# A change to a kernel

A Trainium2 kernel in raw Bass. Each change is traced through the code before it is run; then its result is given, and at the end why.

## The inputs

The reference program's inputs, by name, type and shape:

~~~text
L0_attn_z: float32 [4, 512, 128]
L0_attn_Wqkv: float32 [128, 384]
L0_attn_Wout: float32 [128, 128]
L0_ffn_centroids: float32 [8, 128]
L0_ffn_Wp: float32 [128, 128]
L0_ffn_bp: float32 [128]
L0_ffn_W1: float32 [8, 128, 512]
L0_ffn_b1: float32 [8, 512]
L0_ffn_W2: float32 [8, 512, 128]
L0_ffn_b2: float32 [8, 128]
L1_attn_Wq: float32 [128, 128]
L1_attn_bq: float32 [128]
L1_attn_Wk: float32 [128, 8]
L1_attn_bk: float32 [8]
L1_attn_Wv: float32 [128, 8]
L1_attn_bv: float32 [8]
L1_attn_Wo: float32 [128, 128]
L1_attn_bo: float32 [128]
L1_ffn_w_gate: float32 [352, 128]
L1_ffn_w_up: float32 [352, 128]
L1_ffn_w_down: float32 [128, 352]
~~~

## The kernel

This version passes the check below. Parts that the changes do not touch are left out, as marked.

~~~python
from contextlib import ExitStack
import concourse.bass as bass
import numpy as np
from concourse import mybir
F32 = mybir.dt.float32
BF16 = mybir.dt.bfloat16
F32R = mybir.dt.float32r
I32 = mybir.dt.int32
ALU = mybir.AluOpType
ACT = mybir.ActivationFunctionType
AX = mybir.AxisListType
P = 128
B, T, D = 4, 512, 128
NB = T // P
NT = B * NB
H, DK = 16, 8
HG = 4
G = H // HG
VW = 32
E, F, FC = 8, 512, 4
HALVES = 2
TH = NT // HALVES
NTL = 2 * TH + E - 1
XG, YB = 4, 3
I = 352
BLK = 16
TERMS = 6
SR = TERMS * DK
MR = SR
KR = P
SCALE = float(DK) ** -0.5
NEG = -1e30
EPS_LN = 1e-5
MAX_NORM, EPS_BALL, CLIP = 0.95, 1e-7, 0.99
S_BANK = (0, 2)
ST_BANK = (4, 5)
O_BANK = 6
M_BANK = 7
S_UNITS = [(3, (0, 1)), (3, (2, 3)), (2, (0, 1)), (2, (2, 3)), (1, (0, 1, 2, 3)), (0, (0, 1, 2, 3))]
NS = len(S_UNITS)
KB_AT = {0: (0, 512), 1: (512, 384), 3: (896, 128), 2: (1024, 256)}
PW = 1280
NV = 2 * HG + HG // 2
ALONE = 2 * NS
def warm(layer, s, g):
    return s == 0 and (layer == 0 or g >= 2)
# ... lines 47 to 72 left out
            def scores(*units):
                return [(n, s, g, u) for u in units for n in ("S",) + ("WARM",) * warm(layer, s, g) if s < B]
            def turned_scores(*units):
                return [("ST", s - 1, g, u) for u in units if 1 <= s <= B]
            def between(v):
                return [(n, b, k, 0) for n, b, k in misc[v] if 0 <= b < B]
# ... lines 79 to 88 left out
ROUTING = ["LN", "NORM", "XT", "XH", "SQ", "DOT", "R0", "R1", "RA", "RB", "R2", "R3", "R4", "CNT", "RANK", "POS"]
def routing_order(b):
    return [(n, b, 0, 0) for n in ROUTING]
def pairs(name, b, n, tile=0):
    return (name, b, n, tile)
def experts_order():
    rounds = []
    last = HALVES * NTL
    for k in range(-2, last + 1):
# ... lines 98 to 102 left out
        if 0 <= k + 1 < last:
            o.append(("H", k + 1, 0, 0))
        if 0 <= k < last:
            o.append(("HT", k, 0, 0))
        if k >= 1:
            o.append(("Y", k - 1, 0, 0))
        n = k + 2 + XG
        late = [NTL + 2 * (n - NTL - 2), NTL + 2 * (n - NTL - 2) + 1] if NTL + 2 <= n < NTL + 4 else []
        if n < last and not NTL <= n < NTL + XG:
            late = [n]
        o += [("XG", m, 0, 0) for m in late]
        rounds.append(o)
    return rounds
LONE = 6
def fp4_order():
    pairs = NB // 2
    def hidden(m):
        b, t = m // pairs, 2 * (m % pairs)
        if 2 * m < LONE:
            return [("GU", b, t, 0), ("HH", b, t, 0), ("GU", b, t + 1, 0), ("HH", b, t + 1, 0)], []
        return [("GU", b, t, 0), ("GU", b, t + 1, 0)], [("HH", b, t, 0), ("HH", b, t + 1, 0)]
    def rest(m):
        b, k = m // pairs, m % pairs
        return [("HT", b, 2 * k, 0), ("HT", b, 2 * k + 1, 0), ("DN", b, k, 0)]
    o = [("XT", 0, 0, 0), ("LN", 1, 0, 0)] + hidden(0)[0]
    for m in range(B * pairs):
        b, k = m // pairs, m % pairs
        if k == pairs - 1 and b + 1 < B:
            o.append(("XT", b + 1, 0, 0))
            if b and b + 2 < B:
                o.append(("LN", b + 2, 0, 0))
        made, read = hidden(m + 1) if m + 1 < B * pairs else ([], [])
        if k == 0 and b < 2:
            o += [(n, b + 1, 0, 0) for n in ("NORM", "QX")]
        o += made + [("QH", b, k, 0)]
        o += read
        if m > 1:
            o.append(("DA", (m - 2) // pairs, (m - 2) % pairs, 0))
        if m:
            o += rest(m - 1)
        if k == pairs - 1 and b + 2 < B:
            o += [(n, b + 2, 0, 0) for n in (("NORM", "QX") if b else ("LN",))]
    m = B * pairs - 1
    return o + rest(m) + [("DA", n // pairs, n % pairs, 0) for n in (m - 1, m)]
def merged(one, two):
    at = [((i + 0.5) / len(one), 0, i) for i in range(len(one))] + [((i + 0.5) / len(two), 1, i) for i in range(len(two))]
    return [(one, two)[w][i] for _, w, i in sorted(at)]
def network_order():
    def of(stage, steps):
        return [(stage, *step) for step in steps]
    def upto(steps, mark):
        at = steps.index(mark)
        return steps[:at], steps[at:]
    def setup(*names):
        return [("SETUP", n, 0, 0, 0) for n in names]
    (first0, steps0), (first1, steps1) = attention_order(0), attention_order(1)
    o = of("A0", first0[:1]) + setup("QKCOLS") + of("A0", first0[1:2]) + setup("CLEAR")
    before, after = upto(of("A0", first0[2:]), ("A0", "LN", 1, 0, 0))
    o += before + setup("ROWS", "COLS", "CENT", "CENTP", "CENTT", "CNORM") + after + setup("ONES", "LOAD")
    o += of("A0", steps0[0]) + setup("BROWS") + merged(of("A0", steps0[1]), [("SETUP", "LOADE", e, 0, 0) for e in range(E)])
    def flat(lists):
        return [step for r in lists for step in r]
    route = [of("M", routing_order(b)) for b in range(B)]
    scatter, gather = ([[("M", *pairs(n, b, m)) for m in range(2 * NB)] for b in range(B)] for n in ("SCAT", "GATH"))
    weights = [("SETUP", "WS", e, 0, 0) for e in range(E)]
    zeros = [("SETUP", "FILL", n, 0, 0) for n in range(HALVES * NTL)]
    first, rest = upto(of("A0", steps0[2]), ("A0", "WO", 0, 0, 0))
    o += merged(first, zeros[:NTL]) + rest[:1]
    last, rest3 = upto(of("A0", steps0[3]), ("A0", "S", 3, 3, 0))
# ... lines 172 to 179 left out
    def put(r, *steps):
        with_round[r] += of("M", steps)
# ... lines 182 to 220 left out
def network(nc, z, wqkv, wout, cent, wp, bp, w1, b1, w2, b2, wq, bq, wk, bk, wv, bv, wo, bo,
            wg, wu, wd, rope_q, rope_k, pick, out):
    ctx = ExitStack()
    with ctx:
        def sb(name, shape, dt=F32):
            return ctx.enter_context(nc.sbuf_tensor(name, shape, dt))
        def sem(name):
            return ctx.enter_context(nc.semaphore(name))
        ps = ctx.enter_context(nc.psum_tensor("ps", [P, 8, 512], F32))
# ... lines 230 to 238 left out
        ident = sb("ident", [P, P])
        identb = sb("identb", [P, P], BF16)
        fixed = sb("fixed", [P, 3])
# ... lines 242 to 299 left out
        earlier = sb("earlier", [P, P], BF16)
# ... lines 301 to 333 left out
        qs = sb("qs", [P, 3, 2, 48])
        w2f = w2_sb[:].rearrange("p e c n -> p (e c n)")
        gs = w2f[:, 0:2 * I].rearrange("p (s c) -> p s c", s=2)
        hh = w2f[:, 2 * I:6 * I].rearrange("p (s t c) -> p s t c", s=2, t=2)
        hq = w2f[:, 6 * I:(6 + NB) * I].rearrange("p (t c) -> p t c", t=NB)
        stf = stA_all[:].rearrange("p c h t -> p (c h t)").bitcast(F32)
        tmp_h = stf[:, 0:8 * I].rearrange("p (m s c) -> p m s c", m=2, s=2)
# ... lines 341 to 344 left out
        dst = nc.dram_tensor("stack_scratch", [B, 2, TERMS, D, T], BF16).ap()
        w1i = nc.dram_tensor("w1_scratch", [E, P, F], F32).ap()
        xs_d = [nc.dram_tensor(f"pairs_scratch{hf}", [NTL * P, D], F32).ap() for hf in range(HALVES)]
        ys_d = [nc.dram_tensor(f"outs_scratch{hf}", [NTL * P, D], F32).ap() for hf in range(HALVES)]
        dmx = nc.dram_tensor("max_scratch", [B, G, 3, HG, T], BF16).ap()
# ... lines 350 to 358 left out
        M = {n: sem(n + "_m") for n in "xsplit wsplit wupper xnT xh xhT sq dot roots r_a r_b cnt rank rkd pos xtt h ge ht hT y yb acc".split()}
        R = {n: sem(n + "_r") for n in "xs xq hb xnT gu si hh hq ht hqT dn done".split()}
# ... lines 361 to 371 left out
        def link(eng, ins):
            which, s = ("dve", dve_seq) if eng is nc.vector else ("pool", pool_seq)
            cnt[which] += 1
            ins.then_inc(s, 1)
            eng.wait_ge(s, cnt[which])
        N = {n: sem(n) for n in ("stat", "norm", "rstd", "xt")}
        both = ("xnT q k v qhi khi qrest krest qmid kmid split vraw va store "
                "sc maxd mt negm mpart st ex pv oTs ot on ont onTs wo xdone").split()
        rotary = "qs ks qf kf qsum ksum kacc kparts rotq rotk bias".split()
        A = []
# ... lines 382 to 384 left out
        def stored(layer, i):
            return mstore[i % 2], 16 * (layer * B * G // 2 + i // 2 + 1)
        loads = {n: [sem(f"{n}{g}") for g in range(G)] for n in ("loadA", "loadB", "mload")}
        STORES = (6, 3)
        NLA = (2, 1)
        def loaded(layer, b):
            return 16 * (NLA[0] * B * layer + NLA[layer] * (b + 1))
        def attention_sync(sp, layer, name, b, g, u):
# ... lines 393 to 400 left out
            elif name == "SPLITK":
                if layer == 0:
                    sp.wait_ge(a["split"], 2 * b + 2)
                    for g0, g1, w in ((0, 3, 0), (3, 5, 1), (5, 6, 2)):
                        sp.dma_start(dst[b, 1, g0:g1].rearrange("g p t -> p g t"),
                                     part[:, 1, w:w + 1, :].broadcast_to([P, g1 - g0, T])).then_inc(a["store"], 16)
            elif name in ("LOADA", "LOADB"):
                st, ld, used, per = (stA, "loadA", "sc", NS) if name == "LOADA" else (stB, "loadB", "st", NV)
# ... lines 409 to 428 left out
        def score_pair(layer, n):
            return S_BANK[0 if layer and n <= ALONE else n % 2]
        def attention_tensor(pe, take, layer, name, b, g, u):
            a = A[layer]
            i = b * G + g
            if name == "S":
# ... lines 435 to 450 left out
                for m, j in enumerate(heads):
# ... lines 452 to 455 left out
                    if m % per == per - 1:
                        diagonal = ps[:, bank, 0:per * w].rearrange("p (h k) -> p h k", k=w)[:, :, w - P:w]
                        last = pe.matmul(diagonal, identb[:], mask_qk[:].unsqueeze(1).broadcast_to([P, per, P]),
                                         start=False, stop=True)
                last.then_inc(a["sc"], 1)
            elif name == "ST":
                n = i * NV + u
# ... lines 463 to 469 left out
                if n >= 2:
                    pe.wait_ge(a["ex"], n - 1)
                bank = ps[:, ST_BANK[n % 2], :]
                todo = ([(u // 2, 0, 0)], [(u // 2, 1, 0), (u // 2, 3, 384)])[u % 2] if u < 2 * HG else [
# ... lines 474 to 487 left out
            elif name == "PV":
                pe.wait_ge(a["ex"], (i + 1) * NV)
                if i == 0 and layer == 0:
                    pe.wait_ge(made, MADE)
# ... lines 492 to 508 left out
            elif name == "XT":
                pe.wait_ge(N["norm"], 2 * B * layer + b + 1)
                take(a["xnT"], b + 1)
                for t in range(NB):
                    last = pe.transpose(misc[:, t * P:(t + 1) * P], xn[:, t, :], ident[:])
                last.then_inc(N["xt"], 1)
            elif name in ("Q", "QS", "K", "KS"):
                if b == 0 and layer == 0:
# ... lines 517 to 522 left out
                m = w.shape[1]
                pe.matmul(misc[0:m, :], w[:], xnT[:], start=True, stop=True).then_inc(a[name.lower()], 1)
            elif name == "V":
                take(a["vraw"], b + 1)
# ... lines 527 to 550 left out
        def powers(g, u):
            if u >= 2 * HG:
                j = 2 * (u - 2 * HG)
                return pT[:, g % 2, j:j + 2, 1024:PW]
            return pT[:, g % 2, u // 2, u % 2 * 512:(u % 2 + 1) * 512]
        def diagonal_blocks(row, u):
            if u >= 2 * HG:
                return row.rearrange("p (h c) -> p h c", h=2)[:, :, 0:P]
            return row.rearrange("p (a c) -> p a c", a=NB)[:, 0:(1, NB)[u % 2]:3, :]
        def attention_scalar(act, layer, name, b, g, u):
            a = A[layer]
            i = b * G + g
            if name == "ST":
# ... lines 564 to 572 left out
                if u >= 2 * HG:
                    src = src.rearrange("p (h c) -> p h c", h=2)
                act.activation(dst_, src, ACT.Exp, scale=SCALE).then_inc(a["ex"], 1)
            elif name == "MT":
                act.wait_ge(a["mt"], i + 1)
                if i >= 2:
                    act.wait_ge(*stored(layer, i - 2))
                elif layer:
                    act.wait_ge(*stored(0, B * G - 2 + i))
                act.activation(mrow[32 * (g % 2):32 * (g % 2) + 3 * HG, :], misc[0:3 * HG, :], ACT.Copy).then_inc(a["negm"], 1)
            elif name == "XT":
                act.wait_ge(N["xt"], 2 * B * layer + b + 1)
                if b:
                    act.wait_ge(a["v"], b)
                act.activation(xnT[:], misc[:], ACT.Copy).then_inc(a["xnT"], 1)
            elif name in ("Q", "K") and layer == 0:
                act.wait_ge(a[name.lower()], b + 1)
                if b:
                    act.wait_ge(a["store"], 16 * STORES[0] * b)
                act.activation(part[:, "QK".index(name), 0, :], misc[:], ACT.Copy).then_inc(a[name.lower() + "hi"], 1)
            elif name in ("QH", "KH"):
                c, m = "QK".index(name[0]), (P, SR)[name == "KH"]
# ... lines 595 to 599 left out
                elif layer:
                    act.wait_ge(A[0]["store"], 16 * STORES[0] * B)
                act.activation(part[0:m, c, 0, :], q32[0:m, 2 * c, :], ACT.Copy).then_inc(a[name[0].lower() + "hi"], 1)
            elif name in ("QM", "KM"):
                c, m = "QK".index(name[0]), (P, SR)[layer and name == "KM"]
                act.wait_ge(a[name[0].lower() + "rest"], b + 1)
                act.activation(part[0:m, c, 1, :], rest_of(layer, c)[0:m], ACT.Copy).then_inc(a[name[0].lower() + "mid"], 1)
            elif name == "V" and layer == 0:
                act.wait_ge(a["v"], b + 1)
                if b >= 2:
                    act.wait_ge(a["va"], b - 1)
                act.activation(vraw[:, b % 2].rearrange("p n d -> p (n d)"), misc[:], ACT.Copy).then_inc(a["vraw"], 1)
            elif name == "PV":
                act.wait_ge(a["pv"], i + 1)
                if i:
                    act.wait_ge(a["ot"], i)
                act.activation(oT[:], ps[:, O_BANK, :], ACT.Copy).then_inc(a["oTs"], 1)
            elif name == "ONT":
                act.wait_ge(a["ont"], b + 1)
                if b:
                    act.wait_ge(a["wo"], b)
                act.activation(onT, misc[:], ACT.Copy).then_inc(a["onTs"], 1)
        def rest_of(layer, c):
            return q32[:, (c, 2 * c + 1)[layer], :]
        def attention_vector(dve, layer, name, b, g, u):
# ... lines 625 to 633 left out
            elif name == "QS":
                dve.wait_ge(a["qs"], b + 1)
                nc.vector.scalar_tensor_tensor(rot[:, 1, :], misc, cols[:, 2:3], rq[:, 1, :], ALU.add,
                                               ALU.mult).then_inc(a["rotq"], 1)
# ... lines 638 to 655 left out
            elif name == "V" and layer:
# ... lines 657 to 659 left out
                nc.vector.tensor_tensor(vraw1[:, b % 2], misc[:, 0:NB * DK].rearrange("p (t c) -> p t c", t=NB),
                                        bvb[:].unsqueeze(1).broadcast_to([P, NB, DK]), ALU.add).then_inc(a["vraw"], 1)
                dve.wait_ge(a["kparts"], b + 1)
                link(nc.vector, nc.vector.tensor_scalar(kA[0:SR, b, :], part[0:SR, 1, 0, :], pick_sb[:, 0:1], None, ALU.mult))
# ... lines 664 to 667 left out
            elif name == "S":
                qb, heads = S_UNITS[u]
                n = i * NS + u
                if u == 0 and i >= 2:
                    dve.wait_ge(a["mpart"], i - 1)
                dve.wait_ge(a["sc"], n + 1)
                w = (qb + 1) * P
                nh = len(heads)
# ... lines 676 to 680 left out
                else:
                    src = ps[:, pair, :].rearrange("p (h k) -> p h k", k=w)
                nc.vector.tensor_reduce(mx[:, g % 2, qb, heads[0]:heads[0] + nh], src, AX.X, ALU.max).then_inc(a["maxd"], 1)
            elif name == "MP":
                dve.wait_ge(a["maxd"], (i + 1) * NS)
# ... lines 686 to 711 left out
        def attention_gpsimd(pool, layer, name, b, g, u):
# ... lines 713 to 736 left out
            elif name == "VA":
# ... lines 738 to 740 left out
                if layer:
                    pool.wait_ge(N["norm"], 2 * B * layer + b + 1)
                    xs = x[:, b * NB:(b + 1) * NB, :]
                    nc.gpsimd.tensor_tensor(xs, xs, bob[:].unsqueeze(1).broadcast_to([P, NB, D]), ALU.add).then_inc(a["bias"], 1)
                if layer == 0:
                    nc.gpsimd.tensor_copy(vA[:, :, :, 0:DK], vraw[:, b % 2].rearrange("p n (h c) -> p n h c", h=H)).then_inc(a["va"], 1)
                else:
                    nc.gpsimd.tensor_copy(vA[:, :, 0, 0:DK], vraw1[:, b % 2]).then_inc(a["va"], 1)
        def setup_sync(sp, name, c):
            if name == "LOAD":
                sp.wait_ge(cleared, 3)
                sp.dma_start(stB[MR:MR + 3, 1], fill[:].unsqueeze(1).broadcast_to([3, 2 * HG, T])).then_inc(ld_fill, 16)
            elif name == "FILL":
                if c == 0:
                    sp.wait_ge(cleared, 4)
                    sp.wait_ge(ld_fill, 16)
                sp.dma_start(xs_d[c // NTL][c % NTL * P:(c % NTL + 1) * P, :].rearrange("(p n) d -> p n d", p=P // 2),
                             b1r[P // 2:P, 0:D].bitcast(F32).unsqueeze(1).broadcast_to([P // 2, 2, D])).then_inc(ld_fill, 16)
            elif name == "LOADE":
                if c == 0:
# ... lines 761 to 764 left out
            elif name == "LOADX":
                sp.wait_ge(ld_e, 32)
                sp.wait_ge(scat, 16 * 2 * TH)
                sp.wait_ge(N["xt"], B + 2)
                for e in range(E - 2, E):
                    sp.dma_start(w2_sb[:, e], w2[e].rearrange("(c p) n -> p c n", p=P)).then_inc(ld_e, 16)
# ... lines 771 to 776 left out
        def setup_tensor(pe, take, name, c):
            bank = setup["su_bank"]
            if name == "COLS":
# ... lines 780 to 782 left out
                for k, (row, n) in enumerate(((0, P), (2, P), (3, P), (5, SR), (6, SR))):
                    last = pe.matmul(misc[0:n, k:k + 1], rows[0:1, row, 0:n], ones[0:1, 0:1], start=True, stop=True)
                last.then_inc(bank, 1)
            elif name == "CENTT":
                take(setup["su_took"], 2)
                pe.wait_ge(setup["su_cent"], 4)
                pe.transpose(misc[:, 0:E], csq[:], ident[0:E, 0:E]).then_inc(bank, 1)
            elif name == "CNORM":
                take(setup["su_took"], 3)
                pe.matmul(misc[:, 0:E], ones[:], cpT2[:], start=True, stop=True).then_inc(bank, 1)
            elif name == "TW":
                pe.wait_ge(setup["su_wq"], c + 1)
                take(setup["su_took"], 4 + c)
                for r in range(3):
                    m = min(P, I - r * P)
                    if c < 2:
                        last = pe.transpose(misc[:, r * P:r * P + m], w_in[0:m, c, r, :], ident[0:m, 0:m])
                    else:
                        last = pe.transpose(misc[0:m, r * P:(r + 1) * P], w_dn[:, r * P:r * P + m], ident[:])
                last.then_inc(bank, 1)
        def block_scales(v, n, sc, inv):
            link(nc.vector, nc.vector.tensor_reduce(sc, v.rearrange("p (k c) -> p k c", c=BLK), AX.X, ALU.max,
                                                    apply_absolute_value=True))
            tiny, below_one = (fixed[:, k:k + 1].broadcast_to(sc.shape) for k in range(2))
            link(nc.vector, nc.vector.scalar_tensor_tensor(sc, sc, 1.0 / 6.0, tiny, ALU.mult, ALU.max))
            link(nc.vector, nc.vector.reciprocal(inv, sc))
            return nc.vector.tensor_tensor(inv, inv, below_one, ALU.mult)
        def binades(v, n, inv, tmp):
            y, m = (tmp[:, k, 0:n] for k in range(2))
            link(nc.vector, nc.vector.tensor_tensor(y.rearrange("p (k c) -> p k c", c=BLK), v.rearrange("p (k c) -> p k c", c=BLK),
                                                    inv.unsqueeze(2).broadcast_to([P, n // BLK, BLK]), ALU.mult))
            link(nc.vector, nc.vector.tensor_scalar(m.bitcast(I32), y.bitcast(I32), 0x7F800000, None, ALU.bitwise_and))
            return nc.vector.tensor_scalar(m, m, 1.0, 1.5 * 2.0 ** 22, ALU.max, ALU.mult)
        def on_grid(eng, n, tmp):
            y, m = (tmp[:, k, 0:n] for k in range(2))
            link(eng, eng.tensor_tensor(y, y, m, ALU.add))
            return eng.tensor_tensor(y, y, m, ALU.subtract)
        def scaled(eng, n, out_, sc, tmp):
            return eng.tensor_tensor(out_.rearrange("p (k c) -> p k c", c=BLK),
                                     tmp[:, 0, 0:n].rearrange("p (k c) -> p k c", c=BLK),
                                     sc.unsqueeze(2).broadcast_to([P, n // BLK, BLK]), ALU.mult)
        def setup_vector(dve, name, c):
            v, took, bank = nc.vector, setup["su_took"], setup["su_bank"]
            if name == "CLEAR":
                v.memset(stA[:, 1].rearrange("p h t -> p (h t)"), 0.0).then_inc(cleared, 1)
            elif name == "QKCOLS":
                dve.wait_ge(ld_w0, 32)
                for n, w in ((0, wqp[0]), (1, wkp)):
                    v.tensor_copy(w[:].rearrange("p (d h) -> p d h", h=H),
                                  wqkv_sb[:, n * D:(n + 1) * D].rearrange("p (h d) -> p d h", h=H)).then_inc(made_w, 1)
            elif name == "ROWS":
                setup_rows_vector(dve)
            elif name == "COLS":
                dve.wait_ge(bank, 1)
                v.tensor_copy(cols[:, 0:3], misc[:, 0:3])
                v.tensor_copy(cols[0:SR, 3:5], misc[0:SR, 3:5]).then_inc(took, 1)
            elif name == "BROWS":
                dve.wait_ge(ld_b, 16 * 5)
                dve.wait_ge(made, MADE)
                dve.wait_ge(cleared, 3)
                link(v, v.tensor_scalar(row32i[:], row32i[:], 31, None, ALU.bitwise_and))
                link(v, v.tensor_copy(row32[:], row32i[:]))
# ... lines 845 to 850 left out
            elif name == "CENT":
                dve.wait_ge(ld_e, 16 * 2)
                link(v, v.tensor_tensor(csq[:], cent_sb[:], cent_sb[:], ALU.mult))
                link(v, v.reduce_sum(cs[:, 0:1], csq[:], AX.X))
                v.tensor_scalar(cs[:, 1:2], cs[:, 0:1], EPS_BALL ** 2, None, ALU.max).then_inc(setup["su_cent"], 1)
            elif name == "CENTP":
                dve.wait_ge(setup["su_cent"], 3)
# ... lines 858 to 876 left out
            elif name == "QV":
# ... lines 878 to 880 left out
                link(v, on_grid(v, m, tmp_w))
                scaled(v, m, w, sc, tmp_w).then_inc(setup["su_wq"], 1)
                dve.wait_ge(setup["su_wq"], c + 1)
            elif name == "TW":
# ... lines 885 to 890 left out
        def setup_rows_vector(dve):
# ... lines 892 to 909 left out
            v.tensor_copy(k6[:, :, 0:half_d], bk_[:, :, half_d:].broadcast_to([1, TERMS, half_d]))
            v.tensor_copy(k6[:, :, half_d:], bk_[:, :, 0:half_d].broadcast_to([1, TERMS, half_d])).then_inc(setup["su_cent"], 1)
        def setup_scalar(act, name, c):
            if name == "WS":
                if c == 0:
                    act.wait_ge(ld_we, 16 * (2 * E - 2))
                act.activation(w_hi[:, c, :], w_lo[:, c, :].bitcast(F32), ACT.Copy).then_inc(M["wupper"], 1)
        def setup_gpsimd(pool, name, c):
            if name == "WS":
# ... lines 919 to 923 left out
            elif name == "ONES":
# ... lines 925 to 928 left out
                nc.gpsimd.iota(order8[:], pattern=[[-1, E]], base=E, channel_multiplier=0,
                               allow_small_or_imprecise_dtypes=True).then_inc(made, 1)
                nc.gpsimd.memset(onesb[:], 1.0).then_inc(made, 1)
                link(nc.gpsimd, nc.gpsimd.memset(earlier[:], 1.0))
# ... lines 933 to 937 left out
                nc.gpsimd.iota(fulls[:], pattern=[[P, E]], base=0, channel_multiplier=0,
                               allow_small_or_imprecise_dtypes=True).then_inc(made, 1)
                nc.gpsimd.iota(slots[:], pattern=[[1, NTL]], base=0, channel_multiplier=0,
                               allow_small_or_imprecise_dtypes=True).then_inc(made, 1)
                nc.gpsimd.iota(row32i[:], pattern=[[0, 1]], base=0, channel_multiplier=1).then_inc(made, 1)
                pool.wait_ge(made, MADE)
# ... lines 944 to 947 left out
        def norm_vector(dve, n, name, b, ready, to=None):
# ... lines 949 to 959 left out
            else:
                dve.wait_ge(N["rstd"], n + 1)
                if n:
                    dve.wait_ge(N["xt"], n)
                for t in range(NB):
                    ins = nc.vector.scalar_tensor_tensor(xn[:, t, :] if to is None else to[:, t, :], xs[:, t, :], mv[:, t, 0:1],
                                                         rstd[:, t:t + 1].broadcast_to([P, D]), ALU.subtract, ALU.mult)
                ins.then_inc(N["norm"], 1)
        def norm_gpsimd(pool, n):
            pool.wait_ge(N["stat"], n + 1)
            link(nc.gpsimd, nc.gpsimd.tensor_scalar(veps[:], mv[:, :, 1], EPS_LN, None, ALU.add))
            nc.gpsimd.tensor_tensor(rstd[:], veps[:], half[:, 0:NB], ALU.pow).then_inc(N["rstd"], 1)
        def uses(hf, r, ring):
            return sum(1 for n in range((hf + 1) * NTL) if n % ring == r)
# ... lines 974 to 987 left out
        def experts_tensor(pe, take, name, b, e, f):
            n = b
            if name == "XT":
                pe.wait_ge(N["norm"], B + b + 1)
                take(M["xnT"], b + 1)
                for t in range(NB):
                    last = pe.transpose(misc[:, t * P:(t + 1) * P], xe[b // 2][:, b % 2 * NB + t, :], ident[:])
                last.then_inc(N["xt"], 1)
            elif name == "XH":
                pe.wait_ge(M["xnT"], b + 1)
                take(M["xhT"], b + 1)
                pe.matmul(misc, wp_sb[:], xmT, start=True, stop=True).then_inc(M["xh"], 1)
            elif name == "DOT":
                pe.wait_ge(M["sq"], b + 1)
# ... lines 1002 to 1007 left out
            elif name == "RANK":
# ... lines 1009 to 1014 left out
                pe.matmul(misc[:, NB * E:2 * NB * E], onesb[:], counted[:].rearrange("p t e -> p (t e)"),
                          start=True, stop=True).then_inc(M["rank"], 1)
            elif name == "REG":
                hf, k = n // NTL, n % NTL
# ... lines 1019 to 1021 left out
            elif name == "XTT":
# ... lines 1023 to 1025 left out
                else:
                    pe.wait_ge(A[0]["oTs"], B * G)
                pe.transpose(turned, xg[:, n % XG, :], ident[:]).then_inc(M["xtt"], 1)
            elif name == "H":
                hf, k = n // NTL, n % NTL
                pe.wait_ge(M["xsplit"], n + 1)
                if n == 0:
                    pe.wait_ge(M["wsplit"], E)
                    pe.wait_ge(A[0]["maxd"], B * G * NS)
                    pe.wait_ge(A[0]["ex"], B * G * NV)
                if n >= 2:
                    pe.wait_ge(M["ge"], n - 1)
# ... lines 1038 to 1042 left out
                pe.matmul(bank, x_lo[:, n % 2, :], whi, start=False, stop=False)
                pe.matmul(bank, hot[:, hf, k:k + 1].broadcast_to([P, P]), b1r[:], start=False, stop=True).then_inc(M["h"], 1)
            elif name == "HT":
                pe.wait_ge(M["ge"], n + 1)
# ... lines 1047 to 1051 left out
            elif name == "Y":
# ... lines 1053 to 1060 left out
                for c in range(FC):
                    pe.matmul(o, hT[:, n % 2, c * P:(c + 1) * P], w2e[:, bass.ds(tiles[n] + c * D, D)],
                              start=(c == 0), stop=False)
                pe.matmul(o, hot[:, hf, k:k + 1].broadcast_to([P, P]), b2r[:], start=False, stop=True).then_inc(M["y"], 1)
        turned, made_out = ps[:, O_BANK, 0:P], ps[:, ST_BANK[1], 0:P]
        def experts_scalar(act, name, b, e, f):
            n = b
            if name == "XT":
                act.wait_ge(N["xt"], B + b + 1)
                if b:
                    act.wait_ge(M["dot"], b)
                act.activation(xmT, misc, ACT.Copy).then_inc(M["xnT"], 1)
            elif name == "XH":
                act.wait_ge(M["xh"], b + 1)
# ... lines 1075 to 1079 left out
            elif name == "H":
                act.wait_ge(M["h"], n + 1)
                if n >= 2:
                    act.wait_ge(M["ht"], n - 1)
                act.activation(h_sb[:, n % 2, :], ps[:, S_BANK[1] + n % 2, :], ACT.Gelu).then_inc(M["ge"], 1)
            elif name == "HT":
                act.wait_ge(M["ht"], n + 1)
                if n >= 2:
                    act.wait_ge(M["y"], n - 1)
                act.activation(hT[:, n % 2, :], ps[:, ST_BANK[0], :], ACT.Copy).then_inc(M["hT"], 1)
            elif name == "Y":
                act.wait_ge(M["y"], n + 1)
                if n >= YB:
                    act.wait_ge(st_y[n % YB], 16 * (n // YB))
                act.activation(yb[:, n % YB, :], made_out, ACT.Copy).then_inc(M["yb"], 1)
        def experts_vector(dve, name, b, e, f):
            v = nc.vector
# ... lines 1097 to 1112 left out
            elif name == "RANK":
                dve.wait_ge(M["rank"], b + 1)
                link(v, v.tensor_copy(rank[:], misc[:, 0:NB * E].rearrange("p (t e) -> p t e", e=E)))
                v.tensor_reduce(e8[:, 2], misc[:, NB * E:2 * NB * E].rearrange("p (t e) -> p e t", e=E),
                                AX.X, ALU.add).then_inc(M["rkd"], 1)
            elif name == "POS":
                place_vector(dve, b)
# ... lines 1120 to 1142 left out
            def tokens(ap):
                return ap.unsqueeze(1).broadcast_to(tee)
            def before(out_, n):
                link(v, v.tensor_tensor(e88[:], lower8[:], n.unsqueeze(1).broadcast_to(eee), ALU.mult))
                link(v, v.tensor_reduce(out_, e88[:], AX.X, ALU.add))
            def tiles_of(out_):
                link(v, v.tensor_tensor(e88[:], count.unsqueeze(2).broadcast_to(eee), fulls[:].unsqueeze(1).broadcast_to(eee), ALU.is_gt))
                link(v, v.tensor_reduce(out_, e88[:], AX.X, ALU.add))
# ... lines 1151 to 1186 left out
        def route_vector(dve, b, part):
            v = nc.vector
            eight = [P, NB, E]
            def each(ap):
                return ap.unsqueeze(2).broadcast_to(eight)
            def same(ap):
                return ap.unsqueeze(1).broadcast_to(eight)
# ... lines 1194 to 1197 left out
            if part == "0":
                v.tensor_scalar(ss, rt[:, :, E], EPS_BALL ** 2, None, ALU.max).then_inc(M["r_b"], 1)
            elif part == "1":
                dve.wait_ge(M["roots"], 2 * b + 1)
# ... lines 1202 to 1232 left out
            elif part == "4":
# ... lines 1234 to 1236 left out
                link(v, v.reciprocal(w_, s_))
                link(v, v.tensor_tensor(two[:, 1], two[:, 0], w_.unsqueeze(2).broadcast_to([P, NB, 2]), ALU.mult))
                for k in range(2):
                    link(v, v.tensor_copy(share[:, k, b * NB:(b + 1) * NB], two[:, 1, :, 1 - k]))
# ... lines 1241 to 1251 left out
                pool.wait_ge(M["r_b"], 2 * b + 2)
                g_.tensor_tensor(two[:, 3], two[:, 2], phalf[:].rearrange("p (t k) -> p t k", t=NB), ALU.pow).then_inc(M["roots"], 1)
            elif name in ("SCAT", "GATH"):
                t, k = e // 2, e % 2
                hf, row = b // 2, b % 2 * NB + t
                if f:
                    pool.wait_ge(M["xtt"], f)
                at = bass.IndirectOffsetOnAxis(ap=pos_i[:, b, k, t:t + 1], axis=0)
                if name == "SCAT":
                    if e == 0:
                        pool.wait_ge(M["pos"], b + 1)
                        pool.wait_ge(ld_fill, 16 * (1 + HALVES * NTL))
                    g_.indirect_dma_start(xs_d[hf], at, xe[hf][:, row, :], None).then_inc(scat, 16)
                else:
                    if e == 0 and b % 2 == 0:
                        for r in range(YB):
                            pool.wait_ge(st_y[r], 16 * uses(hf, r, YB))
                        if hf:
                            pool.wait_ge(M["y"], HALVES * NTL)
                            pool.wait_ge(M["acc"], TH)
                        else:
                            pool.wait_ge(A[0]["wo"], B)
                            pool.wait_ge(scat, 16 * 2 * NT)
                    g_.indirect_dma_start(yg[hf][k][:, row, :], None, ys_d[hf], at).then_inc(ld_yg[b % 2], 16)
        def gu_bank(n):
            return 0 if n <= LONE else 2 * (n % 2)
        def turn_bank(n):
            return ps[:, O_BANK, :] if n % 2 and n > LONE - 4 else misc
        def down_at(m):
            if m < LONE // 2 - 2:
                return ps[:, 0:2, I:I + P]
            return ps[:, ST_BANK[m % 2], 0:2 * P].rearrange("p (k c) -> p k c", k=2)
        def fp4_tensor(pe, take, name, b, t, u):
            n = b * NB + t
            if name == "XT":
                pe.wait_ge(R["xq"], b + 1)
                take(R["xnT"], b + 1)
                for k in range(NB):
                    last = pe.transpose(misc[:, k * P:(k + 1) * P], xn[:, k, :], ident[:])
                last.then_inc(N["xt"], 1)
            elif name == "GU":
                if t == 0:
                    pe.wait_ge(R["xnT"], b + 1)
                if n == 0:
                    pe.wait_ge(A[1]["maxd"], B * G * NS)
                elif n < LONE:
                    pe.wait_ge(R["hh"], n)
                elif n == LONE:
                    pe.wait_ge(R["hh"], n)
                    pe.wait_ge(A[1]["ex"], B * G * NV)
                else:
                    pe.wait_ge(R["hh"], n - 1)
                if n == LONE + 2:
                    pe.wait_ge(R["done"], LONE // 2 - 2)
                for c in range(2):
                    last = pe.matmul(ps[:, gu_bank(n) + c, 0:I], xqT[:, b % 2, t * P:(t + 1) * P], wguT[:, c, :],
                                     start=True, stop=True)
                last.then_inc(R["gu"], 1)
            elif name == "HT":
                pe.wait_ge(R["hq"], n // 2 + 1)
                if turn_bank(n) is misc:
                    take(R["hqT"], n + 1)
                elif n >= LONE - 1:
                    pe.wait_ge(R["hqT"], n - 1)
                else:
                    pe.wait_ge(A[1]["oTs"], B * G)
                for r in range(3):
                    m = min(P, I - r * P)
                    last = pe.transpose(turn_bank(n)[0:m, r * P:(r + 1) * P], hq[:, t, r * P:r * P + m], ident[:])
                last.then_inc(R["ht"], 1)
            elif name == "DN":
                m = b * (NB // 2) + t
                if m < LONE // 2 - 2:
                    pe.wait_ge(R["hh"], 2 * m + 6)
                if m > 1:
                    pe.wait_ge(R["done"], m - 1)
                for k in range(2):
                    pe.wait_ge(R["hqT"], 2 * m + k + 1)
                    for r in range(3):
                        w = min(P, I - r * P)
                        last = pe.matmul(down_at(m)[:, k, :], hqT[0:w, k, r, :], wdT[0:w, r, :],
                                         start=(r == 0), stop=(r == 2))
                last.then_inc(R["dn"], 1)
        def fp4_scalar(act, name, b, t, u):
            n = b * NB + t
            if name == "XT":
                act.wait_ge(N["xt"], 3 * B + b + 1)
                if b >= 2:
                    act.wait_ge(R["gu"], (b - 1) * NB)
                if b == 0:
                    act.wait_ge(A[1]["store"], 16 * STORES[1] * B)
                    act.wait_ge(A[1]["kacc"], B)
                act.activation(xqT[:, b % 2, :], misc, ACT.Copy).then_inc(R["xnT"], 1)
            elif name == "GU":
                act.wait_ge(R["gu"], n + 1)
                if n >= 2:
                    act.wait_ge(R["hh"], n - 1)
                if n < LONE:
                    act.activation(gs[:, n % 2, :], ps[:, gu_bank(n), 0:I], ACT.Tanh, scale=0.5).then_inc(R["si"], 1)
                else:
                    act.activation(gs[:, n % 2, :], ps[:, gu_bank(n), 0:I], ACT.Silu).then_inc(R["si"], 1)
            elif name == "HT":
                act.wait_ge(R["ht"], n + 1)
                if n >= 2:
                    act.wait_ge(R["dn"], n // 2)
                elif n == 0:
                    act.wait_ge(A[1]["va"], B)
                bank = turn_bank(n)
                act.activation(hqT[:, n % 2, 0:2, :].rearrange("p r c -> p (r c)"), bank[:, 0:2 * P], ACT.Copy)
                act.activation(hqT[0:I - 2 * P, n % 2, 2, :], bank[0:I - 2 * P, 2 * P:3 * P], ACT.Copy).then_inc(R["hqT"], 1)
        def fp4_vector(dve, name, b, t, u):
            v = nc.vector
            n = b * NB + t
            if name in ("LN", "NORM"):
                norm_vector(dve, 3 * B + b, name, b, (A[1]["xdone"], b + 1))
            elif name == "QX":
                dve.wait_ge(N["norm"], 3 * B + b + 1)
                if b:
                    dve.wait_ge(R["xq"], b)
                sc, inv = (qs[:, 0, k, 0:T // BLK] for k in range(2))
                xf = xn[:].rearrange("p t d -> p (t d)")
                link(v, block_scales(xf, T, sc, inv))
                binades(xf, T, inv, tmp_x).then_inc(R["xs"], 1)
            elif name == "HH":
                dve.wait_ge(R["si"], n + 1)
                if n >= 4:
                    dve.wait_ge(R["hb"], n // 2 - 1)
                h, g, up = hh[:, (n // 2) % 2, n % 2, :], gs[:, n % 2, :], ps[:, gu_bank(n) + 1, 0:I]
                if n < LONE:
                    link(v, v.scalar_tensor_tensor(h, g, 1.0, ps[:, gu_bank(n), 0:I], ALU.add, ALU.mult))
                    v.scalar_tensor_tensor(h, h, 0.5, up, ALU.mult, ALU.mult).then_inc(R["hh"], 1)
                else:
                    v.tensor_tensor(h, up, g, ALU.mult).then_inc(R["hh"], 1)
            elif name == "QH":
                m = b * 2 + t
                dve.wait_ge(R["hh"], 2 * m + 2)
                if m >= 2:
                    dve.wait_ge(R["hq"], m - 1)
                hv = hh[:, m % 2].rearrange("p t c -> p (t c)")
                sc, inv = (qs[:, 1 + m % 2, k, 0:2 * I // BLK] for k in range(2))
                link(v, block_scales(hv, 2 * I, sc, inv))
                binades(hv, 2 * I, inv, tmp_h[:, m % 2]).then_inc(R["hb"], 1)
            elif name == "DA":
                m = b * 2 + t
                dve.wait_ge(R["dn"], m + 1)
                xt = x[:, 2 * m:2 * m + 2, :]
                v.tensor_tensor(xt, down_at(m), xt, ALU.add).then_inc(R["done"], 1)
        def fp4_gpsimd(pool, name, b, t, u):
            if name == "LN":
                norm_gpsimd(pool, 3 * B + b)
            elif name == "QH":
                m = b * 2 + t
                pool.wait_ge(R["hb"], m + 1)
                if b:
                    pool.wait_ge(R["ht"], (b - 1) * NB + 2 * t + 2)
                link(nc.gpsimd, on_grid(nc.gpsimd, 2 * I, tmp_h[:, m % 2]))
                scaled(nc.gpsimd, 2 * I, hq[:, 2 * t:2 * t + 2, :].rearrange("p t c -> p (t c)"),
                       qs[:, 1 + m % 2, 0, 0:2 * I // BLK], tmp_h[:, m % 2]).then_inc(R["hq"], 1)
            elif name == "QX":
                pool.wait_ge(R["xs"], b + 1)
                link(nc.gpsimd, on_grid(nc.gpsimd, T, tmp_x))
                scaled(nc.gpsimd, T, xn[:].rearrange("p t d -> p (t d)"), qs[:, 0, 0, 0:T // BLK], tmp_x).then_inc(R["xq"], 1)
                pool.wait_ge(R["xq"], b + 1)
        order = network_order()
        block = ctx.enter_context(nc.Block())
        @block.sync
        def _(sp):
            xv = z.rearrange("b (n p) d -> p b n d", p=P)
            sp.dma_start(x[:, 0:NB, :], xv[:, 0]).then_inc(ld_x[0], 16)
            sp.dma_start(wqkv_sb[:], wqkv).then_inc(ld_w0, 16)
            sp.dma_start(wo_sb[0][:], wout).then_inc(ld_w0, 16)
            for b in range(1, B):
                sp.dma_start(x[:, b * NB:(b + 1) * NB, :], xv[:, b]).then_inc(ld_x[b], 16)
            sp.dma_start(wq1[:], wq).then_inc(ld_w1, 16)
            sp.dma_start(wkv1[:, 0, :], wk).then_inc(ld_w1, 16)
            sp.dma_start(wkv1[:, 1, :], wv).then_inc(ld_w1, 16)
            sp.dma_start(wo_sb[1][:], wo).then_inc(ld_w1, 16)
# ... lines 1429 to 1450 left out
            for b in range(B):
                sp.wait_ge(R["done"], (b + 1) * (NB // 2))
                sp.dma_start(ov[:, b], x[:, b * NB:(b + 1) * NB, :]).then_inc(out_done, 16)
            sp.wait_ge(out_done, 16 * B)
# ... lines 1455 to 1460 left out
            def take(s, value):
                if free[0]:
                    pe.wait_ge(*free[0])
                free[0] = (s, value)
# ... lines 1465 to 1474 left out
        def _(act):
            for stage, *step in order:
                if stage in ("A0", "A1"):
                    attention_scalar(act, int(stage[1]), *step)
                elif stage == "SETUP":
                    setup_scalar(act, *step[:2])
                elif stage == "M":
                    experts_scalar(act, *step)
                elif stage == "F":
                    fp4_scalar(act, *step)
# ... lines 1485 to 1500 left out
        def _(pool):
            link(nc.gpsimd, nc.gpsimd.memset(ident[:], 0.0))
            link(nc.gpsimd, nc.gpsimd.affine_select(ident[:], ident[:], compare_op=ALU.not_equal, fill=1.0, base=0,
                                                    pattern=[[-1, P]], channel_multiplier=1))
            nc.gpsimd.tensor_copy(identb[:], ident[:]).then_inc(made, 1)
            for m, step, mul in ((mask_qk, -1, 1), (mask_kq, 1, -1)):
                link(nc.gpsimd, nc.gpsimd.memset(m[:], 0.0))
# ... lines 1508 to 1522 left out
MADE = 16
_INS = ["L0_attn_z", "L0_attn_Wqkv", "L0_attn_Wout", "L0_ffn_centroids", "L0_ffn_Wp", "L0_ffn_bp", "L0_ffn_W1",
        "L0_ffn_b1", "L0_ffn_W2", "L0_ffn_b2", "L1_attn_Wq", "L1_attn_bq", "L1_attn_Wk", "L1_attn_bk", "L1_attn_Wv",
        "L1_attn_bv", "L1_attn_Wo", "L1_attn_bo", "L1_ffn_w_gate", "L1_ffn_w_up", "L1_ffn_w_down"]
def shape_constants():
    pos = np.arange(T, dtype=np.float32)
    freqs = (np.float32(1.0) / np.float32(10000.0) ** (np.arange(0, DK, 2, dtype=np.float32) / np.float32(DK)))
    ang = pos[None, :] * freqs.astype(np.float32)[:, None]
    s, c = np.sin(ang), np.cos(ang)
    cc, ss = np.concatenate([c, -c]), np.concatenate([s, s])
    rope_q = np.stack([np.repeat(cc, H, 0), np.repeat(ss, H, 0)]).astype(np.float32)
    rope_k = np.stack([np.tile(cc, (TERMS, 1)), np.tile(ss, (TERMS, 1))]).astype(np.float32)
    pick = np.zeros((SR, 3), np.float32)
    for term, p in enumerate((0, 0, 0, 1, 1, 2)):
        pick[term * DK:(term + 1) * DK, p] = 1.0
    return {"rope_q": rope_q, "rope_k": rope_k, "pick": pick}
def kernel(**inputs):
# ... lines 1540 to 1545 left out
    for name, a in given:
        arrays[f"in_{name}_dram"] = a
        args.append(nc.dram_tensor(f"in_{name}_dram", a.shape, _mybir.dt.from_np(a.dtype), kind="ExternalInput").ap())
    args.append(nc.dram_tensor("out_0_dram", (B, T, D), F32, kind="ExternalOutput").ap())
# ... lines 1550 to 1553 left out
~~~

## The check

Each version is built for the chip and then run in the instruction-level simulator with its race detector on. The run must end, and the outputs must be finite and agree with the reference within bounds. A version can fail by a data race, a semaphore race, a deadlock, NaN or inf, wrong values, a read of memory that it has not written, or a refusal by the build. The simulator fills memory that was never written with NaN and refuses most reads of bytes that still belong to an earlier tile.

## Change 1, to the kernel above

~~~diff
--- before.py
+++ after.py
@@ -811,6 +811,8 @@
             y, m = (tmp[:, k, 0:n] for k in range(2))
             link(nc.vector, nc.vector.tensor_tensor(y.rearrange("p (k c) -> p k c", c=BLK), v.rearrange("p (k c) -> p k c", c=BLK),
                                                     inv.unsqueeze(2).broadcast_to([P, n // BLK, BLK]), ALU.mult))
+            return powers_of_two(y, m)
+        def powers_of_two(y, m):
             link(nc.vector, nc.vector.tensor_scalar(m.bitcast(I32), y.bitcast(I32), 0x7F800000, None, ALU.bitwise_and))
             return nc.vector.tensor_scalar(m, m, 1.0, 1.5 * 2.0 ** 22, ALU.max, ALU.mult)
         def on_grid(eng, n, tmp):
@@ -1280,7 +1282,9 @@
         def down_at(m):
             if m < LONE // 2 - 2:
                 return ps[:, 0:2, I:I + P]
-            return ps[:, ST_BANK[m % 2], 0:2 * P].rearrange("p (k c) -> p k c", k=2)
+            return ps[:, ST_BANK[0], 0:2 * P].rearrange("p (k c) -> p k c", k=2)
+        def scales_at(m):
+            return ps[:, S_BANK[1] + m % 2, :] if m < 2 else ps[:, ST_BANK[1], m % 2 * 2 * P:(m % 2 + 1) * 2 * P]
         def fp4_tensor(pe, take, name, b, t, u):
             n = b * NB + t
             if name == "XT":
@@ -1301,6 +1305,8 @@
                     pe.wait_ge(A[1]["ex"], B * G * NV)
                 else:
                     pe.wait_ge(R["hh"], n - 1)
+                if n == LONE + 1:
+                    pe.wait_ge(R["hb"], 2)
                 if n == LONE + 2:
                     pe.wait_ge(R["done"], LONE // 2 - 2)
                 for c in range(2):
@@ -1323,14 +1329,15 @@
                 m = b * (NB // 2) + t
                 if m < LONE // 2 - 2:
                     pe.wait_ge(R["hh"], 2 * m + 6)
-                if m > 1:
-                    pe.wait_ge(R["done"], m - 1)
+                if m:
+                    pe.wait_ge(R["done"], m)
                 for k in range(2):
                     pe.wait_ge(R["hqT"], 2 * m + k + 1)
                     for r in range(3):
                         w = min(P, I - r * P)
                         last = pe.matmul(down_at(m)[:, k, :], hqT[0:w, k, r, :], wdT[0:w, r, :],
-                                         start=(r == 0), stop=(r == 2))
+                                         start=(r == 0), stop=False)
+                    last = pe.matmul(down_at(m)[:, k, :], ident[:], x[:, 2 * m + k, :], start=False, stop=True)
                 last.then_inc(R["dn"], 1)
         def fp4_scalar(act, name, b, t, u):
             n = b * NB + t
@@ -1359,6 +1366,10 @@
                 bank = turn_bank(n)
                 act.activation(hqT[:, n % 2, 0:2, :].rearrange("p r c -> p (r c)"), bank[:, 0:2 * P], ACT.Copy)
                 act.activation(hqT[0:I - 2 * P, n % 2, 2, :], bank[0:I - 2 * P, 2 * P:3 * P], ACT.Copy).then_inc(R["hqT"], 1)
+            elif name == "DA":
+                m = b * 2 + t
+                act.wait_ge(R["dn"], m + 1)
+                act.activation(x[:, 2 * m:2 * m + 2, :], down_at(m), ACT.Copy).then_inc(R["done"], 1)
         def fp4_vector(dve, name, b, t, u):
             v = nc.vector
             n = b * NB + t
@@ -1388,14 +1399,18 @@
                 if m >= 2:
                     dve.wait_ge(R["hq"], m - 1)
                 hv = hh[:, m % 2].rearrange("p t c -> p (t c)")
-                sc, inv = (qs[:, 1 + m % 2, k, 0:2 * I // BLK] for k in range(2))
-                link(v, block_scales(hv, 2 * I, sc, inv))
-                binades(hv, 2 * I, inv, tmp_h[:, m % 2]).then_inc(R["hb"], 1)
-            elif name == "DA":
-                m = b * 2 + t
-                dve.wait_ge(R["dn"], m + 1)
-                xt = x[:, 2 * m:2 * m + 2, :]
-                v.tensor_tensor(xt, down_at(m), xt, ALU.add).then_inc(R["done"], 1)
+                n_ = 2 * I // BLK
+                sc = qs[:, 1 + m % 2, 0, 0:n_]
+                top, inv = (scales_at(m)[:, k * n_:(k + 1) * n_] for k in range(2))
+                if m == 2:
+                    dve.wait_ge(A[1]["ex"], B * G * NV)
+                link(v, v.tensor_reduce(top, hv.rearrange("p (k c) -> p k c", c=BLK), AX.X, ALU.max, apply_absolute_value=True))
+                link(v, v.scalar_tensor_tensor(sc, top, 1.0 / 6.0, fixed[:, 0:1].broadcast_to(sc.shape), ALU.mult, ALU.max))
+                link(v, v.reciprocal(inv, sc))
+                y, e_ = (tmp_h[:, m % 2, k, :] for k in range(2))
+                link(v, v.scalar_tensor_tensor(y.rearrange("p (k c) -> p k c", c=BLK), hv.rearrange("p (k c) -> p k c", c=BLK), 1.0 - 2.0 ** -24,
+                                               inv.unsqueeze(2).broadcast_to([P, n_, BLK]), ALU.mult, ALU.mult))
+                powers_of_two(y, e_).then_inc(R["hb"], 1)
         def fp4_gpsimd(pool, name, b, t, u):
             if name == "LN":
                 norm_gpsimd(pool, 3 * B + b)
~~~

### Trace

1. The diff, hunk by hunk.
- `binades` is split; its last two operations become `powers_of_two(y, m)`.
- `down_at(m)` for m >= 1 always uses bank 4. The new `scales_at(m)` gives bank 2 (m=0), bank 3 (m=1), then halves of bank 5.
- GU with n == 7 gains a wait for `R["hb"]` >= 2.
- DN waits for `R["done"]` >= m whenever m > 0, and each half's group ends with a matmul of `ident` and `x[:, 2 * m + k, :]`.
- DA moves from DVE to ACT: a Copy from `down_at(m)` into `x`, incrementing `done`.
- QH computes `top` and `inv` in PSUM, keeps `sc` in `qs`, and folds the constant 1 - 2^-24 into the multiply. At m == 2 it waits for `A[1]["ex"]`.

2. Does the split of `binades` change anything? `y, m` are passed as the same slices, the first operation is still linked, and the mask is linked before the last operation. QX still receives the returned instruction and attaches `xs`. In QH, `tmp_h` is `stf[:, 0:8 * I]` split as m=2, s=2, so c = 704 = 2I, and `tmp_h[:, m % 2, k, :]` is exactly the full row. Equivalent.

3. Can DN's tighter wait deadlock? Loop trip m=2 places GU6, GU7, QH2, HH6, HH7, DA0, HT2, HT3, DN1. DN1 needs done >= 1. ACT runs Silu6, Silu7, DA0; DA0 needs dn >= 1 from DN0, which PE issued in trip 1. Trip m=5 has DA3 before DN4, which needs done >= 4, the count from DA0 to DA3. At the tail, trip 7 has DA5 then DN6 (done >= 6). Then `rest(7)` is HT14, HT15, DN7, followed by DA6, DA7. DN7 needs done >= 7. ACT does HT14 (dn >= 7, from DN6), then HT15, then DA6 (dn >= 7), giving done = 7. PE issues both transposes before DN7, and turn 15 waits for hqT >= 14. DN7 then runs, and DA7 follows. No cycle at the tail.

4. Is the GU7 wait reachable? QH1 (`hb` = 2) precedes GU7 in the order and needs hh >= 4, from HH0 to HH3. GU8 needs done >= 1, met by DA0 in trip 2. Both point backwards in the common order.

5. Is bank 4 free for DN1? Layer 1's ST used banks 4 and 5, read by ACT's Exp. PE passed GU6's `pe.wait_ge(A[1]["ex"], B * G * NV)` before DN1. From m = 2 on, DN(m) overwrites what DA(m-1) reads, and `pe.wait_ge(R["done"], m)` orders it. One bank is therefore enough.

6. Are banks 2 and 3 free for QH0 and QH1? Layer 1's scores used them through `score_pair`. QH0 waits for hh >= 2, which follows GU0, which waited for `maxd` at its full count. The next PE writer is GU7, and `hb` >= 2 comes from the last operation of QH1, after both uses of `inv`. GU1 to GU6 stay in banks 0 and 1. Some attention lines are left out (WARM's bank), but WARM exists only at s == 0. QH2 writes bank 5 after its own `ex` wait, and no fp4 PE or ACT instruction touches bank 5 any more. DVE alone uses it from then on, and its operations are linked.

7. Are the PSUM operands legal? The reduce reads SBUF `hv` and writes fp32 PSUM. The first scalar_tensor_tensor reads PSUM `top` and SBUF `fixed`. The reciprocal reads SBUF `sc`. The multiply reads SBUF `hv` and PSUM `inv`. Each has at most one PSUM tensor input, and the Trainium skill's PSUM page allows one, with 4-byte writes. n_ = 704 / 16 = 44, so columns 0:88 fit even in half a bank. Pool reads only `qs[:, 1 + m % 2, 0, 0:44]`, which is still written as `sc` and still guarded by `hq` >= m - 1. Pool cannot touch PSUM, and `inv` is never given to it.

8. Does the arithmetic move values? 1 - 2^-24 is exact in fp32. Before, `inv` was scaled by `below_one`, whose value is set on a left-out line; now `hv` is lowered by about an ulp before multiplying by `inv`. If `below_one` is that constant, the results differ by rounding in the last bit. That flips a grid choice only very near a tie. Zero stays zero, and `sc` keeps its lower bound from `fixed[:, 0:1]`.

9. Is the residual right? The matmul computes ident.T @ x[:, 2m+k, :], a [128, 128] block that lands at the same tokens as hqT.T @ wdT. With `start=False` it accumulates on the columns just written by the same group. For m >= 1 both k groups share bank 4; k=1's start clears bits only after k=0 has ended, so no partial sum is lost. Who wrote x? Layer 1's `xdone` is waited for by `norm_vector` of the same batch, and the chain norm, xq, XT, GU, HH, QH, HT, hqT reaches PE. DA writes x only after dn >= m + 1, so after those reads. Tiles reach 15, inside NT = 16. The output DMA waits for `done`, now raised only by ACT in order.

10. What order went away when DA left DVE? DA0 reads `ps[:, 0:2, I:I + P]`, banks 0 and 1. GU6 also writes banks 0 and 1, and Silu6 on ACT waited for gu >= 7, so DA0 cannot meet GU6's write. GU8 waits for done >= 1. But HH6 on DVE reads bank 1, columns 0:352. Before, DVE ran HH6 and DA0 in sequence. Now ACT's DA0 follows Silu7, whose wait is hh >= 6, met by HH5. Nothing orders HH6 against DA0.

11. How far does that go? Both are reads, at disjoint columns (0:352 and 352:480), so no value can change under either by memory order. The Trainium skill's PSUM page says that two engines reading one bank and quadrant at once do collide on silicon. Does it come together in time? GU7 is released by `hb` = 2, then Silu7 and DA0 follow. On DVE, after the same QH1, come NORM and QX of batch 2 and all of QH2, several operations of 512 to 704 elements, before HH6. DA0 should normally finish first. It is an unordered read pair, not an unordered write.

12. Do other ACT and DVE pairs share a bank? DA for m >= 1 reads bank 4, where DVE never works. Silu n reads bank 0 or 2 and HH n reads 1 or 3. QH0 and QH1 in banks 2 and 3 meet Tanh or Silu6 in bank 0. These are clean.

13. Weighing: waits, banks and semaphore counts close for all writes, and operands are legal. The riskiest new access is DA0 on ACT beside HH6 in bank 1: the read pair is unordered, with neither side writing and the DVE work before HH6 separating them in time. For writes, that region is closed by `pe.wait_ge(R["done"], LONE // 2 - 2)` at GU8. The forecast is a pass, with a bank conflict between those two reads as the main alternative.

Verdict before the run: it passes the check (chance of passing: 69 in 100).

### Result

The version failed with a data race.

~~~text
PsumBankConflict: PSUM bank conflict (core 0): DVE READ(ps) and the earlier Activation READ(ps) both use PSUM bank 1, partitions 0-31, and nothing orders them: the earlier instruction is Activation instruction #605 and engine DVE is only synchronized with Activation instructions through #603.
Prior Instruction I-8868 : ACT Activation wait:S[dn_r]>=1 out=[dt.float32@x_set:[[2048, 128], [1, 256]]] in=[dt.float32@ps_set+352:[[4096, 128], [512, 2], [1, 128]], 0, 1, 0] func=ActivationFunctionType.Copy  update:S[done_r]++1
Current Instruction I-11192 : DVE TensorTensor wait:S[hb_r]>=2 out=[dt.float32@w2_sb_set+1408:[[4096, 128], [1, 352]]] in=[dt.float32@ps_set+512:[[4096, 128], [1, 352]], dt.float32@w2_sb_set:[[4096, 128], [1, 352]]] op=AluOpType.mult  update:S[hh_r]++1
~~~

## Trying a fix

Steps 10 and 11 found it: DA0 is Activation #605, waiting `dn_r` >= 1; HH6 is the DVE TensorTensor at `ps_set+512`, bank 1. DVE knows Activation only through #603, likely Silu6. HH6 must wait for DA0's `done`; timing orders nothing. No other printed ACT-DVE bank pair shows this slip.

~~~diff
--- before.py
+++ after.py
@@ -1386,4 +1386,6 @@
             elif name == "HH":
                 dve.wait_ge(R["si"], n + 1)
+                if n == LONE:
+                    dve.wait_ge(R["done"], LONE // 2 - 2)
                 if n >= 4:
                     dve.wait_ge(R["hb"], n // 2 - 1)
~~~

HH6 now waits for `done` >= 1, which only DA0 can supply, so its bank 1 read follows. The new risk is a cycle: DA0 needs DN0, Silu6 and Silu7; these need HH0 to HH5, QH0, QH1, GU6 and GU7, all ahead of HH6 on their engines, so none appears. HH8 and later reads follow HH6 on DVE. What remains is a hidden fault in left-out lines, or a last-bit difference in the rewritten scaling. Chance of passing: 86 in 100.

The patched version passed the check.

The pass confirms that ordering HH6 after DA0 clears the reported conflict without a deadlock, and that the values stay within bounds. It settles nothing about a chip. The patch cures the fault and keeps the change: one wait supplies the missing order. Through ACT's queue HH6 also comes after Silu7, and GU8's own `done` wait is now implied by its `hh` >= 7. "Likely Silu6" remains an inference.

## Why change 1 failed

The rule comes from the message and from the Trainium skill's PSUM page: two engines that use one bank and quadrant at once collide, reads against reads included, even at disjoint columns. Before the change, HH6 and DA0 both ran on the DVE queue, which kept their reads apart. On a chip, overlapping reads raise the error and mostly return wrong data.

The trace in hindsight. Step 11 went wrong, after step 10 had found the exact pair: "Nothing orders HH6 against DA0." Step 11 cited the rule that reads collide, then set it aside with "DA0 should normally finish first", as if operation lengths on DVE counted as order. The check fails accesses of two engines to one bank and quadrant when nothing orders them. Step 11's "no value can change under either by memory order" also misses the page's finding that colliding reads return wrong data.

Step 13 named the unordered read pair, but again took separation in time for order and the absence of a write for safety, and ranked the certain missing order as an alternative.

Step 12 is inexact: for n < LONE, HH also reads `ps[:, gu_bank(n), 0:I]`, bank 0. That is harmless, as HH n waits for `si` >= n + 1 and each GU n from 1 to 6 waits for `hh` >= n.

To carry over. When a PSUM read moves from one engine to another, check it against every access by the old engine to the same bank and quadrant, reads and disjoint columns included. Between two engines, accept as order a chain of semaphore waits on increments attached to compute instructions or a drain, joined by each engine's own queue, or a barrier that drains both, never estimated durations.
